# A change to a kernel

A Trainium2 kernel in raw Bass. Each change is traced through the code before it is run; then its result is given, and at the end why.

## The inputs

The reference program's inputs, by name, type and shape:

~~~text
x: float32 [50000, 128]
src: int32 [25000]
dst: int32 [25000]
edge_attr_128: float32 [25000, 128]
L0_gnn_g1: float32 [128]
L0_gnn_b1: float32 [128]
L0_gnn_g2: float32 [128]
L0_gnn_b2: float32 [128]
L0_gnn_eps_gin: float32 []
L0_gnn_Wg1: float32 [128, 128]
L0_gnn_bg1: float32 [128]
L0_gnn_Wg2: float32 [128, 128]
L0_gnn_bg2: float32 [128]
L0_gnn_Wf1: float32 [128, 512]
L0_gnn_bf1: float32 [512]
L0_gnn_Wf2: float32 [512, 128]
L0_gnn_bf2: float32 [128]
~~~

## The kernel

This version passes the check below.

~~~python
from contextlib import ExitStack
import concourse.bass as bass
from concourse import mybir
ALU = mybir.AluOpType
ACT = mybir.ActivationFunctionType
F32 = mybir.dt.float32
I32 = mybir.dt.int32
F32R = mybir.dt.float32r
BF16 = mybir.dt.bfloat16
P = 128
J = 4
BLOCK = P * J
NODE_TURN = 6
EDGE_TURN = 3
EPS = 1e-5
EDGE_LAG = 3
NODE_LAG = 7
SP_LAG = 9
SUMS_AT = 2
LEAD = 3
class Item:
    def __init__(self, value, unroll, k, rows):
        self.value, self.unroll, self.k, self.rows = value, unroll, k, rows
        self.at = value * unroll + k
        self.fixed = isinstance(value, int)
    def slot(self, depth):
        return self.k % depth
    def uses(self, depth):
        return self.value * (self.unroll // depth) + self.k // depth
    def is_number(self, n):
        return self.fixed and self.k == n
class Work:
    def __init__(self, count, tail_rows, unroll):
        self.count, self.tail_rows, self.unroll = count, tail_rows, unroll
    def at_step(self, t):
        def item_of(o):
            if t - o < 0 or t - o >= self.count:
                return None
            return Item(0, self.unroll, t - o, self.tail_rows if t - o == self.count - 1 else P)
        return item_of
    def in_loop(self, n, k):
        return lambda o: Item(n, self.unroll, k - o, P)
def nothing(o):
    return None
def edges_then_nodes(eng, edges, nodes, edge_lag, node_lag, step):
    first, last = 2, (edges.count - 2) // EDGE_TURN
    for t in range(LEAD, first * EDGE_TURN):
        step(nothing, edges.at_step(t), (0, 1), True)
    with eng.Fori(first, last) as n:
        for k in range(EDGE_TURN):
            step(nothing, edges.in_loop(n, k), (0, 1), True)
    for t in range(last * EDGE_TURN, edges.count + edge_lag):
        step(nothing, edges.at_step(t), (0, 1), True)
    first, last = 2, (nodes.count - 1) // NODE_TURN
    for t in range(-1, first * NODE_TURN):
        step(nodes.at_step(t), nothing, (), True)
    with eng.Fori(first, last) as n:
        for k in range(NODE_TURN):
            step(nodes.in_loop(n, k), nothing, (), True)
    for t in range(last * NODE_TURN, nodes.count + node_lag):
        step(nodes.at_step(t), nothing, (), True)
def edges_beside_nodes(eng, edges, nodes, edge_lag, node_lag, step):
    def peeled(t):
        step(nodes.at_step(t), edges.at_step(LEAD + (t + 1) // 2), ((t + 1) % 2,), False)
    first = 2
    last = 2 * (edges.count - 2 - LEAD) // NODE_TURN
    for t in range(-1, first * NODE_TURN):
        peeled(t)
    with eng.Fori(first, last) as n:
        for k in range(NODE_TURN):
            step(nodes.in_loop(n, k), edges.in_loop(n, LEAD + (k + 1) // 2), ((k + 1) % 2,), False)
    for t in range(last * NODE_TURN, nodes.count + node_lag):
        peeled(t)
def reached(eng, sem, value):
    if isinstance(value, int) and value <= 0:
        return
    eng.wait_ge(sem, value)
def gnn_kernel(nc, x, edge_attr, edge_cols, dst_rows, g1, b1, g2, b2, eps_gin,
               Wg1, bg1, Wg2, bg2, Wf1, bf1, Wf2, bf2, out):
    N, D = x.shape
    E = edge_attr.shape[0]
    DF = Wf1.shape[1]
    KF = DF // P
    NB, NC = -(-N // BLOCK), -(-E // BLOCK)
    NB_TAIL, NC_TAIL = (N - (NB - 1) * BLOCK) // J, (E - (NC - 1) * BLOCK) // J
    assert LEAD <= EDGE_LAG
    assert D == P and NB_TAIL * J + (NB - 1) * BLOCK == N and NC_TAIL * J + (NC - 1) * BLOCK == E
    NODES, EDGES = Work(NB, NB_TAIL, NODE_TURN), Work(NC, NC_TAIL, EDGE_TURN)
    ZERO_W = 1024
    ZERO_ROWS = 4096
    AGGR_ROWS = -(-(N + BLOCK) // ZERO_W) * ZERO_W
    aggr = nc.dram_tensor("aggr_sums", (AGGR_ROWS, D), F32, kind="Internal").ap()
    FINE_ROWS = 6 * ZERO_ROWS
    ZERO_PARTS = ([(hi - ZERO_ROWS // 2, hi) for hi in range(AGGR_ROWS, AGGR_ROWS - FINE_ROWS, -ZERO_ROWS // 2)]
                  + [(max(0, hi - ZERO_ROWS), hi) for hi in range(AGGR_ROWS - FINE_ROWS, 0, -ZERO_ROWS)])
    def zeroed_for(c):
        return sum(hi > AGGR_ROWS - (c + 2) * (ZERO_ROWS // 2) for _, hi in ZERO_PARTS)
    with ExitStack() as ctx:
        def sb(name, shape, dt=F32):
            return ctx.enter_context(nc.sbuf_tensor(name, shape, dt))
        def pb(name):
            return ctx.enter_context(nc.psum_tensor(name, [P, J, P], F32))
        def sem(name):
            return ctx.enter_context(nc.semaphore(name))
        def ring_sems(name, depth):
            return [sem(f"{name}{i}") for i in range(depth)]
        ident = sb("ident", [P, P])
        later = sb("later", [P, BLOCK])
        spare = sb("spare", [P, J])
        zeros = sb("zeros", [P, ZERO_W])
        ones = sb("ones", [P, P], BF16)
        ones_col = sb("ones_col", [P, 1])
        minus_half = sb("minus_half", [P, 2 * J])
        g1_row = sb("g1_row", [P, J, D])
        g1e_row = sb("g1e_row", [P, J, D])
        b1_row = sb("b1_row", [P, J, D])
        bias_row = sb("bias_row", [P, 2, D])
        bias_rest = sb("bias_rest", [P, 2, D])
        bias_part = sb("bias_part", [P, 3, 2, D], BF16)
        bias_rows = sb("bias_rows", [P, 2, J, D], BF16)
        eps_col = sb("eps_col", [P, 1])
        b1_col = sb("b1_col", [P, 1])
        b1e_col = sb("b1e_col", [P, 1])
        bg1_col = sb("bg1_col", [P, 1])
        bg1e_col = sb("bg1e_col", [P, 1])
        g2_col = sb("g2_col", [P, 1])
        b2_col = sb("b2_col", [P, 1])
        bf1_col = sb("bf1_col", [P, KF])
        wg1 = sb("wg1", [P, D])
        wg2 = sb("wg2", [P, D])
        wf1 = sb("wf1", [P, DF])
        wf1g = sb("wf1g", [P, DF])
        wf1_high, wf1_low = (sb(f"wf1_{n}", [P, DF], F32R) for n in ("high", "low"))
        bf1e_col = sb("bf1e_col", [P, KF])
        wf2 = sb("wf2", [P, KF, D])
        o_dst = sb("o_dst", [NC, BLOCK], I32)
        o_high, o_low, o_high_limit, o_low_limit, o_above, o_below, o_bad = (
            sb(f"o_{n}", [NC, 1]) for n in ("high", "low", "high_limit", "low_limit", "above", "below", "bad"))
        o_flag = sb("o_flag", [1, 1], I32)
        e_x, e_attr, e_relu, e_z, e_attrb, e_sum, e_msg, e_merged = (
            sb(f"e_{n}", [P, 3, J, D]) for n in ("x", "attr", "relu", "z", "attrb", "sum", "msg", "merged"))
        e_cols = sb("e_cols", [P, 3, 2, J], I32)
        e_dst = sb("e_dst", [P, 3, BLOCK], I32)
        e_dstf, e_toward, e_count, e_extra = (
            sb(f"e_{n}", [P, 3, J]) for n in ("dstf", "toward", "count", "extra"))
        e_minus = sb("e_minus", [P, 3, J])
        e_match = sb("e_match", [P, 3, J * (J + 1) // 2 * P])
        e_index = sb("e_index", [P, 3, J], I32)
        e_stat = sb("e_stat", [P, 3, 2, J, 6])
        e_mom = sb("e_mom", [P, 3, 2, J, 2])
        e_var = sb("e_var", [P, 3, 2, J])
        e_rstd = sb("e_rstd", [P, 3, J])
        e_shift = sb("e_shift", [P, 3, J])
        n_x, n_h, n_x2b = (sb(f"n_{n}", [P, 6, J, D]) for n in ("x", "h", "x2b"))
        n_aggr, n_relu, n_x2 = (sb(f"n_{n}", [P, 3, J, D]) for n in ("aggr", "relu", "x2"))
        n_z, n_zg, n_in, n_z2, n_out = (sb(f"n_{n}", [P, 2, J, D]) for n in ("z", "zg", "in", "z2", "out"))
        n_inT, n_gT = (sb(f"n_{n}", [P, 2, J, P]) for n in ("inT", "gT"))
        n_z2T_high, n_z2T_low = (sb(f"n_z2T_{n}", [P, 2, J, P], F32R) for n in ("high", "low"))
        n_act = sb("n_act", [P, KF, J, P])
        n_stat = sb("n_stat", [P, 6, 2, J, 6])
        n_mom = sb("n_mom", [P, 6, 2, J, 2])
        n_var, n_rstd = (sb(f"n_{n}", [P, 6, 2, J]) for n in ("var", "rstd"))
        n_stat2 = sb("n_stat2", [P, 6, J, 6])
        n_mom2 = sb("n_mom2", [P, 6, J, 2])
        n_shift, n_var2, n_rstd2, n_shift2 = (
            sb(f"n_{n}", [P, 6, J]) for n in ("shift", "var2", "rstd2", "shift2"))
        p_in, p_g, p_gout, p_z2, p_out, p_merged = (
            pb(f"p_{n}") for n in ("in", "g", "gout", "z2", "out", "merged"))
        p_f = [pb(f"p_f{i}") for i in range(2)]
        (s_edge_param, s_node_param, s_const, s_ones, s_eps, s_scaled_params, s_b1g, s_b2f, s_wf1, s_bf1, s_bias, s_zeros, s_part, s_rows,
         s_order_in, s_bounds, s_order, s_bad, s_flag) = (sem(f"s_{n}") for n in (
             "edge_param", "node_param", "const", "ones", "eps", "scaled_params", "b1g", "b2f", "wf1", "bf1", "bias", "zeros", "part", "rows",
             "order_in", "bounds", "order", "bad", "flag"))
        s_zeroed = [sem(f"s_zeroed{i}") for i in range(len(ZERO_PARTS))]
        q_attr, q_cols, q_dst, q_gather, q_scatter = (
            ring_sems(f"q_{n}", 3) for n in ("attr", "cols", "dst", "gather", "scatter"))
        (s_ecopy, s_etoward, s_estat, s_emom, s_eminus, s_erelu, s_estatu, s_emomu, s_evar0, s_evar, s_erstd,
         s_eshift, s_ez, s_ezg, s_eattrb, s_esum, s_emsg, s_ematch, s_eextra, s_eindex, s_emm, s_emerged) = (
            sem(f"s_e{n}") for n in (
                "copy", "toward", "stat", "mom", "minus", "relu", "statu", "momu", "var0", "var", "rstd",
                "shift", "z", "zg", "attrb", "sum", "msg", "match", "extra", "index", "mm", "merged"))
        q_x, q_aggr, q_out = ring_sems("q_x", 6), ring_sems("q_aggr", 3), ring_sems("q_out", 2)
        (s_nstat, s_nmom, s_nrelu, s_nstatu, s_nmomu, s_nvar0, s_nvar, s_nrstd, s_nshift, s_nz, s_nh,
         s_nzg, s_nin, s_tin, s_inT, s_g, s_gT, s_gout, s_x2, s_stat2, s_mom2, s_var2, s_rstd2,
         s_shift2, s_x2b, s_z2, s_tz2, s_z2T, s_z2T_low, s_f, s_act, s_fout, s_nout) = (
            sem(f"s_n{n}") for n in (
                "stat", "mom", "relu", "statu", "momu", "var0", "var", "rstd", "shift", "z", "h",
                "zg", "in", "tin", "inT", "g", "gT", "gout", "x2", "stat2", "mom2", "var2", "rstd2",
                "shift2", "x2b", "z2", "tz2", "z2T", "z2T_low", "f", "act", "fout", "out"))
        def rows_of(dram, item, work):
            if item.is_number(work.count - 1):
                start = 0
            else:
                start = item.value * (-item.unroll * BLOCK * D) + (dram.shape[0] - BLOCK * (item.k + 1)) * D
            return dram.rearrange("n d -> (n d)")[bass.ds(start, item.rows * J * D)].rearrange(
                "(p j d) -> p j d", j=J, d=D)
        def row(vector, times=None):
            if times is None:
                return vector.unsqueeze(0).to_broadcast([P, D])
            return vector.unsqueeze(0).unsqueeze(0).to_broadcast([P, times, D])
        EDGE_PARAMS = [(g1_row[:], row(g1, J)), (b1_row[:], row(b1, J))]
        NODE_PARAMS = [
            (bias_row[:, 0], row(bg2)), (bias_row[:, 1], row(bf2)),
            (eps_col[:], eps_gin.unsqueeze(0).to_broadcast([P, 1])),
            (b1_col[:], b1.unsqueeze(1)), (bg1_col[:], bg1.unsqueeze(1)),
            (g2_col[:], g2.unsqueeze(1)), (b2_col[:], b2.unsqueeze(1)),
            (bf1_col[:], bf1.rearrange("(k p) -> p k", p=P)),
            (wg1[:], Wg1), (wg2[:], Wg2), (wf1[:], Wf1),
            (wf2[:], Wf2.rearrange("(k p) d -> p k d", p=P)),
        ]
        SCATTERED = 16 * J
        MATCH_AT = [sum(J - i for i in range(a)) * P for a in range(J)]
        def first_chunks(step, *times):
            for t in times:
                step(nothing, EDGES.at_step(t), (0, 1), False)
        def branch(eng, edge_lag, node_lag, step):
            eng.wait_ge(s_flag, 1)
            unordered = eng.alloc_register("unordered")
            eng.reg_load(unordered, o_flag[0:1, 0:1])
            with eng.If_eq(unordered, 0):
                edges_beside_nodes(eng, EDGES, NODES, edge_lag, node_lag, step)
            with eng.Else():
                edges_then_nodes(eng, EDGES, NODES, edge_lag, node_lag, step)
        block = ctx.enter_context(nc.Block())
        @block.sync
        def _(sp):
            count_registers = [sp.alloc_register(f"count{i}") for i in range(2)]
            def counts(item, *values):
                if item.fixed:
                    return values
                for register, v in zip(count_registers, values):
                    sp.reg_mov(register, v)
                sp.wait_ge(s_flag, 1)
                return count_registers[0:len(values)]
            def zero_parts_begun(t):
                return 2 if t < 0 else min(len(ZERO_PARTS), 5 + t + max(0, t - 4))
            def set_to_zero(parts):
                for part in parts:
                    lo, hi = ZERO_PARTS[part]
                    a = (hi - lo) * D // P // ZERO_W
                    sp.dma_start(aggr[lo:hi, :].rearrange("(p a r) d -> p a (r d)", p=P, a=a),
                                 zeros[:].unsqueeze(1).to_broadcast([P, a, ZERO_W])).then_inc(s_zeroed[part], 16)
            def load_ends(c):
                s = c.slot(3)
                cols = edge_cols.rearrange("n a -> (n a)")[bass.ds(
                    c.value * (c.unroll * BLOCK * 2) + c.k * BLOCK * 2,
                    c.rows * 2 * J)].rearrange("(p a) -> p a", p=c.rows)
                destinations = dst_rows.rearrange("c i -> (c i)")[bass.ds(
                    c.value * (c.unroll * BLOCK) + c.k * BLOCK, BLOCK)]
                before, gathered = counts(c, c.at - 2, c.uses(3) * 16 * J)
                reached(sp, s_ematch, before)
                reached(sp, s_eindex, before)
                reached(sp, s_etoward, before)
                reached(sp, q_gather[s], gathered)
                sp.dma_start(e_cols[0:c.rows, s].rearrange("p a j -> p (a j)"), cols).then_inc(q_cols[s], 16)
                sp.dma_start(e_dst[:, s, :], destinations.unsqueeze(0).to_broadcast([P, BLOCK])
                             ).then_inc(q_dst[s], 16)
            def load_x(b):
                rows = rows_of(x, b, NODES)
                before, = counts(b, b.at - 5)
                reached(sp, s_x2b, before)
                sp.dma_start(n_x[0:b.rows, b.slot(6)], rows).then_inc(q_x[b.slot(6)], 16)
            def step(node, edge, halves, apart):
                if (c := edge(0)) is not None and apart and c.is_number(LEAD):
                    set_to_zero(range(zero_parts_begun(0), len(ZERO_PARTS)))
                if 0 in halves and (c := edge(0)) is not None:
                    s = c.slot(3)
                    attributes = rows_of(edge_attr, c, EDGES)
                    before, = counts(c, c.at - 2)
                    reached(sp, s_eattrb, before)
                    sp.dma_start(e_attr[0:c.rows, s], attributes).then_inc(q_attr[s], 16)
                if 1 in halves and (c := edge(-1)) is not None:
                    load_ends(c)
                if (b := node(SP_LAG)) is not None:
                    rows = rows_of(out, b, NODES)
                    finished, = counts(b, b.at + 1)
                    sp.wait_ge(s_nout, finished)
                    sp.dma_start(rows, n_out[0:b.rows, b.slot(2)]).then_inc(q_out[b.slot(2)], 16)
                if (b := node(SUMS_AT)) is not None:
                    sums = rows_of(aggr[0:N, :], b, NODES)
                    before, scattered = counts(b, b.at - 2, SCATTERED * (b.value + b.k // 6 + 1))
                    if not apart:
                        sp.wait_ge(q_scatter[(b.k // 2) % 3], scattered)
                    elif b.is_number(0):
                        for q in range(3):
                            sp.wait_ge(q_scatter[q], SCATTERED * len(range(q, NC, 3)))
                    reached(sp, s_nin, before)
                    sp.dma_start(n_aggr[0:b.rows, b.slot(3)], sums).then_inc(q_aggr[b.slot(3)], 16)
                if (b := node(-1)) is not None:
                    load_x(b)
                if (b := node(0)) is not None and b.fixed and not apart:
                    set_to_zero(range(zero_parts_begun(b.k), zero_parts_begun(b.k + 1)))
            load_ends(EDGES.at_step(0)(0))
            first_chunks(step, 0)
            sp.dma_start(o_dst[:], dst_rows).then_inc(s_order_in, 16)
            for to, frm in EDGE_PARAMS:
                sp.dma_start(to, frm).then_inc(s_edge_param, 16)
            first_chunks(step, *range(1, LEAD - 1))
            with nc.allow_non_contiguous_dma(reason="vectors as columns"):
                for to, frm in NODE_PARAMS:
                    sp.dma_start(to, frm).then_inc(s_node_param, 16)
            sp.wait_ge(s_zeros, 1)
            set_to_zero(range(zero_parts_begun(-1)))
            first_chunks(step, LEAD - 1)
            set_to_zero(range(zero_parts_begun(-1), zero_parts_begun(0)))
            branch(sp, 0, SP_LAG, step)
            for q in range(2):
                sp.wait_ge(q_out[q], 16 * len(range(q, NB, 2)))
        @block.gpsimd
        def _(pool):
            nc.gpsimd.memset(ident[:], 0.0).then_inc(s_const, 1)
            nc.gpsimd.memset(later[:], 1.0).then_inc(s_const, 1)
            nc.gpsimd.memset(minus_half[:], -0.5).then_inc(s_const, 1)
            nc.gpsimd.iota(spare[:], [[P, J]], base=N, channel_multiplier=1,
                           allow_small_or_imprecise_dtypes=True).then_inc(s_const, 1)
            nc.gpsimd.iota(o_high_limit[:], [[0, 1]], base=N, channel_multiplier=-2 * BLOCK,
                           allow_small_or_imprecise_dtypes=True).then_inc(s_const, 1)
            nc.gpsimd.iota(o_low_limit[:], [[0, 1]], base=AGGR_ROWS - ZERO_ROWS, channel_multiplier=-ZERO_ROWS // 2,
                           allow_small_or_imprecise_dtypes=True).then_inc(s_const, 1)
            pool.wait_ge(s_const, 6)
            nc.gpsimd.affine_select(out=ident[:], in_=ident[:], compare_op=ALU.not_equal, fill=1.0,
                                    base=0, pattern=[[-1, P]], channel_multiplier=1).then_inc(s_const, 1)
            nc.gpsimd.affine_select(out=later[:, 0:P], in_=later[:, 0:P], compare_op=ALU.is_ge, fill=0.0,
                                    base=0, pattern=[[1, P]], channel_multiplier=-1).then_inc(s_const, 1)
            last_node, last_sum, bound = (pool.alloc_register(n) for n in ("last_node", "last_sum", "bound"))
            pool.reg_mov(last_node, N - 2)
            pool.reg_mov(last_sum, AGGR_ROWS - 2)
            def gather(c):
                r, s = c.rows, c.slot(3)
                pool.wait_ge(q_cols[s], 16 * (c.uses(3) + 1))
                reached(pool, s_erelu, c.at - 2)
                pool.reg_add(bound, last_node, 1)
                for j in range(J):
                    nc.gpsimd.indirect_dma_start(
                        out=e_x[0:r, s, j, :], out_offset=None, in_=x,
                        in_offset=bass.IndirectOffsetOnAxis(ap=e_cols[0:r, s, 0, j:j + 1], axis=0),
                        bounds_check=bound,
                    ).then_inc(q_gather[s], 16)
            LAST_ZEROED = LEAD + NODE_TURN - 1 - EDGE_LAG
            def step(node, edge, halves, apart):
                if (b := node(1)) is not None:
                    r, s = b.rows, b.slot(6)
                    pool.wait_ge(s_nvar, b.at + 1)
                    nc.gpsimd.tensor_tensor(n_rstd[0:r, s], n_var[0:r, s],
                                            minus_half[0:r].rearrange("p (a j) -> p a j", j=J),
                                            ALU.pow).then_inc(s_nrstd, 1)
                if (b := node(4)) is not None:
                    r, s = b.rows, b.slot(6)
                    pool.wait_ge(s_var2, b.at + 1)
                    nc.gpsimd.tensor_tensor(n_rstd2[0:r, s], n_var2[0:r, s], minus_half[0:r, 0:J],
                                            ALU.pow).then_inc(s_rstd2, 1)
                if 0 in halves and (c := edge(0)) is not None:
                    gather(c)
                if 0 in halves and (c := edge(2)) is not None:
                    r, s = c.rows, c.slot(3)
                    if c.is_number(0):
                        pool.wait_ge(s_edge_param, 16 * len(EDGE_PARAMS))
                    pool.wait_ge(q_attr[s], 16 * (c.uses(3) + 1))
                    reached(pool, s_esum, c.at - 2)
                    nc.gpsimd.tensor_tensor(e_attrb[0:r, s], e_attr[0:r, s], b1_row[0:r],
                                            ALU.add).then_inc(s_eattrb, 1)
                    pool.wait_ge(s_evar, c.at + 1)
                    nc.gpsimd.tensor_tensor(e_rstd[0:r, s], e_var[0:r, s, 1], minus_half[0:r, 0:J],
                                            ALU.pow).then_inc(s_erstd, 1)
                if 1 in halves and (c := edge(3)) is not None:
                    r, s = c.rows, c.slot(3)
                    pool.wait_ge(s_emerged, c.at + 1)
                    pool.wait_ge(s_eindex, c.at + 1)
                    if c.fixed and apart and c.k == 0:
                        for q in s_zeroed:
                            pool.wait_ge(q, 16)
                    if c.fixed and not apart and c.k < LAST_ZEROED:
                        for q in s_zeroed[zeroed_for(c.k - 1) if c.k else 0:zeroed_for(c.k)]:
                            pool.wait_ge(q, 16)
                    if c.fixed and not apart and c.k == LAST_ZEROED:
                        for q in s_zeroed[zeroed_for(c.k - 1):]:
                            pool.wait_ge(q, 16)
                    if not c.is_number(0):
                        pool.wait_ge(q_scatter[(c.k - 1) % 3], SCATTERED * (c.value + (c.k - 1) // 3 + 1))
                    pool.reg_add(bound, last_sum, 1)
                    for j in range(J):
                        nc.gpsimd.indirect_dma_start(
                            out=aggr, out_offset=bass.IndirectOffsetOnAxis(
                                ap=e_index[0:r, s, j:j + 1], axis=0),
                            in_=e_merged[0:r, s, j, :], in_offset=None,
                            bounds_check=bound, compute_op=ALU.add,
                        ).then_inc(q_scatter[s], 16)
            first_chunks(step, *range(LEAD))
            branch(pool, EDGE_LAG, 4, step)
        @block.scalar
        def _(act):
            def per_row(to, of, scale, shift, rows):
                for j in range(J):
                    last = nc.scalar.activation(to[0:rows, j, :], of[0:rows, j, :], ACT.Identity,
                                                scale=scale[0:rows, j:j + 1],
                                                bias=shift[0:rows, j:j + 1])
                return last
            def gelu(b, k):
                act.wait_ge(s_f, b.at * KF + (k + 1))
                if k == 0:
                    reached(act, s_fout, b.at)
                nc.scalar.activation(n_act[:, k, :, 0:b.rows], p_f[k % 2][:, :, 0:b.rows],
                                     ACT.Gelu, bias=bf1e_col[:, k:k + 1]).then_inc(s_act, 1)
            def hidden(b):
                act.wait_ge(s_g, b.at + 1)
                reached(act, s_gout, b.at - 1)
                nc.scalar.activation(n_gT[:, b.slot(2), :, 0:b.rows], p_g[:, :, 0:b.rows], ACT.Relu,
                                     bias=bg1e_col[:, 0:1]).then_inc(s_gT, 1)
            def step(node, edge, halves, apart):
                for k in range(max(KF, J)):
                    if k < KF and (b := node(6)) is not None:
                        gelu(b, k)
                    if k < J and (b := node(2)) is not None:
                        if k == 0:
                            act.wait_ge(s_nrstd, b.at + 1)
                            reached(act, s_x2, b.at - 5)
                        r = b.rows
                        last = nc.scalar.activation(n_h[0:r, b.slot(6), k, :], n_relu[0:r, b.slot(3), k, :],
                                                    ACT.Identity, scale=n_rstd[0:r, b.slot(6), 0, k:k + 1])
                        if k == J - 1:
                            last.then_inc(s_nh, 1)
                    if k == 1 and (b := node(3)) is not None:
                        hidden(b)
                if 0 in halves and (c := edge(3)) is not None:
                    act.wait_ge(s_esum, c.at + 1)
                    reached(act, s_emm, c.at - 2)
                    nc.scalar.activation(e_msg[0:c.rows, c.slot(3)], e_sum[0:c.rows, c.slot(3)],
                                         ACT.Relu).then_inc(s_emsg, 1)
                if (b := node(5)) is not None:
                    act.wait_ge(s_tz2, b.at + 1)
                    reached(act, s_f, (b.at - 1) * KF)
                    nc.scalar.activation(n_z2T_high[:, b.slot(2), :, 0:b.rows], p_z2[:, :, 0:b.rows],
                                         ACT.Identity).then_inc(s_z2T, 1)
                if (b := node(2)) is not None:
                    act.wait_ge(s_tin, b.at + 1)
                    reached(act, s_g, b.at - 1)
                    nc.scalar.activation(n_inT[:, b.slot(2), :, 0:b.rows], p_in[:, :, 0:b.rows],
                                         ACT.Identity).then_inc(s_inT, 1)
                if 1 in halves and (c := edge(2)) is not None:
                    act.wait_ge(s_eshift, c.at + 1)
                    reached(act, s_ezg, c.at - 2)
                    per_row(e_z[:, c.slot(3)], e_relu[:, c.slot(3)], e_rstd[:, c.slot(3)],
                            e_shift[:, c.slot(3)], c.rows).then_inc(s_ez, 1)
                if 1 in halves and (c := edge(3)) is not None:
                    act.wait_ge(s_emm, c.at + 1)
                    if not (c.fixed and c.k < 3):
                        act.wait_ge(q_scatter[c.slot(3)], SCATTERED * c.uses(3))
                    nc.scalar.activation(e_merged[0:c.rows, c.slot(3)], p_merged[0:c.rows],
                                         ACT.Identity).then_inc(s_emerged, 1)
                if (b := node(1)) is not None:
                    act.wait_ge(s_nshift, b.at + 1)
                    reached(act, s_nzg, b.at - 1)
                    per_row(n_z[:, b.slot(2)], n_relu[:, b.slot(3)], n_rstd[:, b.slot(6), 1],
                            n_shift[:, b.slot(6)], b.rows).then_inc(s_nz, 1)
                if (b := node(4)) is not None:
                    act.wait_ge(s_shift2, b.at + 1)
                    reached(act, s_tz2, b.at - 1)
                    per_row(n_z2[:, b.slot(2)], n_x2[:, b.slot(3)], n_rstd2[:, b.slot(6)],
                            n_shift2[:, b.slot(6)], b.rows).then_inc(s_z2, 1)
                if 0 in halves and (c := edge(1)) is not None:
                    r, s = c.rows, c.slot(3)
                    act.wait_ge(s_eminus, c.at + 1)
                    reached(act, s_ez, c.at - 2)
                    for j in range(J):
                        last = nc.scalar.activation(e_relu[0:r, s, j, :], e_x[0:r, s, j, :], ACT.Relu,
                                                    bias=e_minus[0:r, s, j:j + 1])
                    last.then_inc(s_erelu, 1)
            first_chunks(step, *range(LEAD))
            act.wait_ge(s_bias, 1)
            act.wait_ge(s_bf1, 1)
            branch(act, EDGE_LAG, 6, step)
        @block.vector
        def _(dve):
            nc.vector.memset(zeros[:], 0.0).then_inc(s_zeros, 1)
            nc.vector.memset(ones[:], 1.0).then_inc(s_ones, 1)
            nc.vector.memset(ones_col[:], 1.0).then_inc(s_ones, 1)
            nc.vector.memset(bias_rows[:], 0.0).then_inc(s_rows, 1)
            dve.wait_ge(s_order_in, 16)
            nc.vector.tensor_reduce(o_high[:], o_dst[:], mybir.AxisListType.X, ALU.max).then_inc(s_bounds, 1)
            nc.vector.tensor_reduce(o_low[:], o_dst[:], mybir.AxisListType.X, ALU.min).then_inc(s_bounds, 1)
            dve.wait_ge(s_bounds, 2)
            dve.wait_ge(s_const, 6)
            nc.vector.tensor_tensor(o_above[:], o_high[:], o_high_limit[:], ALU.is_ge).then_inc(s_order, 1)
            nc.vector.tensor_tensor(o_below[:], o_low[:], o_low_limit[:], ALU.is_lt).then_inc(s_order, 1)
            dve.wait_ge(s_order, 2)
            nc.vector.tensor_tensor(o_bad[:], o_above[:], o_below[:], ALU.add).then_inc(s_order, 1)
            dve.wait_ge(s_bad, 1)
            nc.vector.tensor_copy(o_flag[:], p_in[0:1, 0, 0:1]).then_inc(s_flag, 1)
            def prepare_parameters():
                dve.wait_ge(s_node_param, 16 * len(NODE_PARAMS))
                nc.vector.tensor_scalar(eps_col[:], eps_col[:], 1.0, None, ALU.add).then_inc(s_eps, 1)
                dve.wait_ge(s_eps, 1)
                nc.vector.tensor_scalar(b1e_col[:], b1_col[:], eps_col[:, 0:1], None, ALU.mult).then_inc(s_scaled_params, 1)
                nc.vector.tensor_scalar(wf1g[:], wf1[:], g2_col[:, 0:1], None, ALU.mult).then_inc(s_wf1, 1)
                nc.vector.tensor_scalar(g1e_row[:], g1_row[:], eps_col[:, 0:1], None, ALU.mult).then_inc(s_scaled_params, 1)
                nc.vector.tensor_copy(bias_part[:, 0], bias_row[:]).then_inc(s_part, 1)
                dve.wait_ge(s_wf1, 1)
                nc.vector.tensor_copy(wf1_high[:], wf1g[:]).then_inc(s_wf1, 1)
                dve.wait_ge(s_part, 1)
                nc.vector.tensor_tensor(bias_rest[:], bias_row[:], bias_part[:, 0], ALU.subtract).then_inc(s_part, 1)
                dve.wait_ge(s_part, 2)
                nc.vector.tensor_copy(bias_part[:, 1], bias_rest[:]).then_inc(s_part, 1)
                dve.wait_ge(s_part, 3)
                nc.vector.tensor_tensor(bias_row[:], bias_rest[:], bias_part[:, 1], ALU.subtract).then_inc(s_part, 1)
                dve.wait_ge(s_part, 4)
                nc.vector.tensor_copy(bias_part[:, 2], bias_row[:]).then_inc(s_part, 1)
                dve.wait_ge(s_part, 5)
                dve.wait_ge(s_rows, 1)
                for i in range(3):
                    for j in range(J):
                        last = nc.vector.tensor_copy(bias_rows[32 * i:32 * i + 1, :, j, :],
                                                     bias_part[32 * i:32 * i + 1, i])
                last.then_inc(s_rows, 1)
                dve.wait_ge(s_b1g, 1)
                dve.wait_ge(s_wf1, 2)
                nc.vector.tensor_tensor(wf1_low[:], wf1g[:], wf1_high[:], ALU.subtract).then_inc(s_wf1, 1)
                dve.wait_ge(s_b2f, 1)
                nc.vector.tensor_tensor(bf1e_col[:], p_f[0][:, :, 0], bf1_col[:], ALU.add).then_inc(s_bf1, 1)
                nc.vector.tensor_tensor(bg1e_col[:], p_g[:, 0, 0:1], bg1_col[:], ALU.add).then_inc(s_bias, 1)
            dve.wait_ge(s_const, 8)
            def stats(to, of, rows, done):
                for j in range(J):
                    last = nc.vector.bn_stats(to[0:rows, j, :], of[0:rows, j, :])
                last.then_inc(done, 1)
            def moments(to, of, rows, done):
                for j in range(J):
                    last = nc.vector.bn_aggr(to[0:rows, j, :], of[0:rows, j, :])
                last.then_inc(done, 1)
            def centred_relu(to, of, mom, rows, done):
                for j in range(J):
                    last = nc.vector.tensor_scalar(to[0:rows, j, :], of[0:rows, j, :], mom[0:rows, j, 0:1],
                                                   0.0, ALU.subtract, ALU.max)
                last.then_inc(done, 1)
            def first_variance(var, mom, rows, done):
                nc.vector.tensor_scalar(var[0:rows, 0, :], mom[0:rows, 0, :, 1], EPS, None, ALU.add).then_inc(done, 1)
            def second_variance(var, mom, rows, first, at, done):
                dve.wait_ge(first, at + 1)
                nc.vector.scalar_tensor_tensor(var[0:rows, 1, :], var[0:rows, 0, :], EPS,
                                               mom[0:rows, 1, :, 1], ALU.mult, ALU.add).then_inc(done, 1)
            def shift(node):
                if (b := node(1)) is not None:
                    r, s = b.rows, b.slot(6)
                    dve.wait_ge(s_nrstd, b.at + 1)
                    nc.vector.scalar_tensor_tensor(n_shift[0:r, s], n_mom[0:r, s, 1, :, 0], -1.0, n_rstd[0:r, s, 1],
                                                   ALU.mult, ALU.mult).then_inc(s_nshift, 1)
            def shift2(node):
                if (b := node(4)) is not None:
                    r, s = b.rows, b.slot(6)
                    dve.wait_ge(s_rstd2, b.at + 1)
                    nc.vector.scalar_tensor_tensor(n_shift2[0:r, s], n_mom2[0:r, s, :, 0], -1.0, n_rstd2[0:r, s],
                                                   ALU.mult, ALU.mult).then_inc(s_shift2, 1)
            def z2_low(node):
                if (b := node(5)) is not None:
                    dve.wait_ge(s_z2T, b.at + 1)
                    reached(dve, s_f, (b.at - 1) * KF)
                    nc.vector.tensor_tensor(n_z2T_low[:, b.slot(2), :, 0:b.rows], p_z2[:, :, 0:b.rows],
                                            n_z2T_high[:, b.slot(2), :, 0:b.rows],
                                            ALU.subtract).then_inc(s_z2T_low, 1)
            def relu_stats(node):
                if (b := node(0)) is not None:
                    dve.wait_ge(s_nrelu, b.at + 1)
                    stats(n_stat[:, b.slot(6), 1], n_relu[:, b.slot(3)], b.rows, s_nstatu)
            def relu_stats_done(node):
                if (b := node(0)) is not None:
                    dve.wait_ge(s_nstatu, b.at + 1)
            def relu_moments(node):
                if (b := node(0)) is not None:
                    moments(n_mom[:, b.slot(6), 1], n_stat[:, b.slot(6), 1], b.rows, s_nmomu)
            def first_variance_of(node):
                if (b := node(0)) is not None:
                    dve.wait_ge(s_nmomu, b.at + 1)
                    first_variance(n_var[:, b.slot(6)], n_mom[:, b.slot(6)], b.rows, s_nvar0)
            def second_variance_of(node):
                if (b := node(0)) is not None:
                    second_variance(n_var[:, b.slot(6)], n_mom[:, b.slot(6)], b.rows, s_nvar0, b.at, s_nvar)
            def first_half(c, node):
                if c is not None:
                    s, r = c.slot(3), c.rows
                    dve.wait_ge(q_gather[s], 16 * J * (c.uses(3) + 1))
                    stats(e_stat[:, s, 0], e_x[:, s], r, s_estat)
                relu_stats(node)
                if c is not None:
                    dve.wait_ge(s_estat, c.at + 1)
                    nc.vector.tensor_copy(e_dstf[0:r, s], e_cols[0:r, s, 1, :]).then_inc(s_ecopy, 1)
                    moments(e_mom[:, s, 0], e_stat[:, s, 0], r, s_emom)
                    dve.wait_ge(s_ecopy, c.at + 1)
                    nc.vector.tensor_tensor(e_toward[0:r, s], spare[0:r], e_dstf[0:r, s],
                                            ALU.subtract).then_inc(s_etoward, 1)
                    dve.wait_ge(s_emom, c.at + 1)
                    if (b := node(0)) is not None:
                        dve.wait_ge(s_nstatu, b.at + 1)
                    nc.vector.tensor_scalar(e_minus[0:r, s], e_mom[0:r, s, 0, :, 0], -1.0, None,
                                            ALU.mult).then_inc(s_eminus, 1)
                if c is None:
                    relu_stats_done(node)
                    shift(node)
                relu_moments(node)
                if c is not None:
                    shift(node)
                shift2(node)
                z2_low(node)
                first_variance_of(node)
                if c is not None:
                    dve.wait_ge(q_dst[s], 16 * (c.uses(3) + 1))
                    reached(dve, s_emm, c.at - 2)
                    for a in range(J):
                        w = (J - a) * P
                        last = nc.vector.scalar_tensor_tensor(
                            e_match[0:r, s, MATCH_AT[a]:MATCH_AT[a] + w], e_dst[0:r, s, a * P:BLOCK],
                            e_dstf[0:r, s, a:a + 1], later[0:r, 0:w], ALU.is_equal, ALU.mult,
                            accum_out=e_count[0:r, s, a:a + 1])
                    last.then_inc(s_ematch, 1)
                second_variance_of(node)
            def edge_shift(c):
                if c is not None:
                    r, s = c.rows, c.slot(3)
                    dve.wait_ge(s_erstd, c.at + 1)
                    reached(dve, s_ez, c.at - 2)
                    nc.vector.scalar_tensor_tensor(e_shift[0:r, s], e_mom[0:r, s, 1, :, 0], -1.0, e_rstd[0:r, s],
                                                   ALU.mult, ALU.mult).then_inc(s_eshift, 1)
            def second_half(c, ending, node):
                if c is not None:
                    s, r = c.slot(3), c.rows
                    dve.wait_ge(s_erelu, c.at + 1)
                    stats(e_stat[:, s, 1], e_relu[:, s], r, s_estatu)
                relu_stats(node)
                if c is not None:
                    dve.wait_ge(s_ematch, c.at + 1)
                    dve.wait_ge(s_etoward, c.at + 1)
                    dve.wait_ge(s_estatu, c.at + 1)
                    if (b := node(0)) is not None:
                        dve.wait_ge(s_nstatu, b.at + 1)
                    nc.vector.scalar_tensor_tensor(e_extra[0:r, s], e_count[0:r, s], 1.5, e_toward[0:r, s],
                                                   ALU.is_gt, ALU.mult).then_inc(s_eextra, 1)
                    moments(e_mom[:, s, 1], e_stat[:, s, 1], r, s_emomu)
                    relu_moments(node)
                    if not (c.fixed and c.k < 3):
                        dve.wait_ge(q_scatter[s], SCATTERED * c.uses(3))
                    dve.wait_ge(s_eextra, c.at + 1)
                    nc.vector.tensor_tensor(e_index[0:r, s], e_dstf[0:r, s], e_extra[0:r, s],
                                            ALU.add).then_inc(s_eindex, 1)
                    dve.wait_ge(s_emomu, c.at + 1)
                    first_variance(e_var[:, s], e_mom[:, s], r, s_evar0)
                if c is None:
                    relu_stats_done(node)
                shift(node)
                if c is None:
                    relu_moments(node)
                shift2(node)
                z2_low(node)
                first_variance_of(node)
                if c is not None:
                    second_variance(e_var[:, s], e_mom[:, s], r, s_evar0, c.at, s_evar)
                second_variance_of(node)
                if ending is not None:
                    s, r = ending.slot(3), ending.rows
                    if ending.is_number(0):
                        dve.wait_ge(s_edge_param, 16 * len(EDGE_PARAMS))
                    dve.wait_ge(s_ez, ending.at + 1)
                    reached(dve, s_emsg, ending.at - 2)
                    nc.vector.tensor_tensor(e_sum[0:r, s], e_z[0:r, s], g1_row[0:r], ALU.mult).then_inc(s_ezg, 1)
                    dve.wait_ge(s_ezg, ending.at + 1)
                    dve.wait_ge(s_eattrb, ending.at + 1)
                    nc.vector.tensor_tensor(e_sum[0:r, s], e_sum[0:r, s], e_attrb[0:r, s],
                                            ALU.add).then_inc(s_esum, 1)
            def step(node, edge, halves, apart):
                first, third, fifth = node(0), node(2), node(4)
                if (b := fifth) is not None:
                    r, s = b.rows, b.slot(6)
                    dve.wait_ge(s_gout, b.at + 1)
                    dve.wait_ge(s_nh, b.at + 1)
                    reached(dve, s_z2, b.at - 2)
                    nc.vector.tensor_tensor(n_x2[0:r, b.slot(3)], p_gout[0:r], n_h[0:r, s],
                                            ALU.add).then_inc(s_x2, 1)
                if (b := third) is not None:
                    r = b.rows
                    dve.wait_ge(s_nz, b.at + 1)
                    nc.vector.tensor_tensor(n_zg[0:r, b.slot(2)], n_z[0:r, b.slot(2)], g1e_row[0:r],
                                            ALU.mult).then_inc(s_nzg, 1)
                if (b := first) is not None:
                    dve.wait_ge(q_x[b.slot(6)], 16 * (b.uses(6) + 1))
                    stats(n_stat[:, b.slot(6), 0], n_x[:, b.slot(6)], b.rows, s_nstat)
                if (b := third) is not None:
                    r = b.rows
                    dve.wait_ge(s_nzg, b.at + 1)
                    dve.wait_ge(q_aggr[b.slot(3)], 16 * (b.uses(3) + 1))
                    reached(dve, s_tin, b.at - 1)
                    nc.vector.tensor_tensor(n_in[0:r, b.slot(2)], n_zg[0:r, b.slot(2)], n_aggr[0:r, b.slot(3)],
                                            ALU.add).then_inc(s_nin, 1)
                if (b := node(7)) is not None:
                    r = b.rows
                    dve.wait_ge(s_fout, b.at + 1)
                    if not (b.fixed and b.k < 2):
                        dve.wait_ge(q_out[b.slot(2)], 16 * b.uses(2))
                    nc.vector.tensor_tensor(n_out[0:r, b.slot(2)], p_out[0:r], n_x2b[0:r, b.slot(6)],
                                            ALU.add).then_inc(s_nout, 1)
                if (b := first) is not None:
                    dve.wait_ge(s_nstat, b.at + 1)
                if (b := fifth) is not None:
                    dve.wait_ge(s_x2, b.at + 1)
                    stats(n_stat2[:, b.slot(6)], n_x2[:, b.slot(3)], b.rows, s_stat2)
                if (b := first) is not None:
                    moments(n_mom[:, b.slot(6), 0], n_stat[:, b.slot(6), 0], b.rows, s_nmom)
                if (b := fifth) is not None:
                    r, s = b.rows, b.slot(6)
                    dve.wait_ge(s_stat2, b.at + 1)
                    nc.vector.tensor_tensor(n_x2b[0:r, s], n_x2[0:r, b.slot(3)], n_x[0:r, s],
                                            ALU.add).then_inc(s_x2b, 1)
                    moments(n_mom2[:, s], n_stat2[:, s], r, s_mom2)
                if (b := first) is not None:
                    dve.wait_ge(s_nmom, b.at + 1)
                    reached(dve, s_nh, b.at - 2)
                    centred_relu(n_relu[:, b.slot(3)], n_x[:, b.slot(6)], n_mom[:, b.slot(6), 0], b.rows, s_nrelu)
                if (b := fifth) is not None:
                    r, s = b.rows, b.slot(6)
                    dve.wait_ge(s_mom2, b.at + 1)
                    nc.vector.tensor_scalar(n_var2[0:r, s], n_mom2[0:r, s, :, 1], EPS, None,
                                            ALU.add).then_inc(s_var2, 1)
                if 0 in halves or not halves:
                    first_half(edge(1), node)
                    if 0 in halves:
                        edge_shift(edge(2))
                if 1 in halves:
                    second_half(edge(1), edge(2), node)
            first_chunks(step, *range(LEAD))
            prepare_parameters()
            dve.wait_ge(s_scaled_params, 2)
            branch(dve, EDGE_LAG, NODE_LAG, step)
        @block.tensor
        def _(pe):
            pe.wait_ge(s_order, 3)
            pe.wait_ge(s_ones, 2)
            nc.tensor.matmul(p_in[0:1, 0, 0:1], o_bad[:], ones_col[0:NC, :], start=True, stop=True).then_inc(s_bad, 1)
            pe.wait_ge(s_scaled_params, 1)
            nc.tensor.matmul(p_g[:, 0, 0:1], wg1[:], b1e_col[:], start=True, stop=True).then_inc(s_b1g, 1)
            for k in range(KF):
                last = nc.tensor.matmul(p_f[0][:, k, 0:1], wf1[:, k * P:(k + 1) * P], b2_col[:], start=True, stop=True)
            last.then_inc(s_b2f, 1)
            pe.wait_ge(s_bias, 1)
            pe.wait_ge(s_wf1, 3)
            pe.wait_ge(s_const, 8)
            pe.wait_ge(s_rows, 2)
            def add_bias(to, which):
                nc.tensor.matmul(to[:], ones[:], bias_rows[:, which], start=True, stop=False,
                                 skip_group_check=True)
            def first_product(b, ks):
                for k in ks:
                    reached(pe, s_act, b.at * KF + k - 1)
                    products = ((wf1_low, n_z2T_high), (wf1_high, n_z2T_low), (wf1_high, n_z2T_high))
                    for i, (weights, z2T) in enumerate(products):
                        last = nc.tensor.matmul(p_f[k % 2][:, :, 0:b.rows], weights[:, k * P:(k + 1) * P],
                                                z2T[:, b.slot(2), :, 0:b.rows], start=(i == 0), stop=(i == 2))
                    last.then_inc(s_f, 1)
            def step(node, edge, halves, apart):
                third, fourth, sixth, seventh = node(2), node(3), node(5), node(6)
                if (b := seventh) is not None:
                    pe.wait_ge(s_z2T_low, b.at + 1)
                    first_product(b, (0, 1))
                if (b := fourth) is not None:
                    pe.wait_ge(s_inT, b.at + 1)
                    reached(pe, s_gT, b.at)
                    nc.tensor.matmul(p_g[:, :, 0:b.rows], wg1[:], n_inT[:, b.slot(2), :, 0:b.rows],
                                     start=True, stop=True).then_inc(s_g, 1)
                if (b := seventh) is not None:
                    first_product(b, (2, 3))
                if (b := fourth) is not None:
                    reached(pe, s_x2, b.at)
                    add_bias(p_gout, 0)
                    pe.wait_ge(s_gT, b.at + 1)
                    for j in range(J):
                        last = nc.tensor.matmul(p_gout[0:b.rows, j, :], n_gT[:, b.slot(2), j, 0:b.rows], wg2[:],
                                                start=False, stop=True, skip_group_check=True)
                    last.then_inc(s_gout, 1)
                if (b := sixth) is not None:
                    pe.wait_ge(s_z2, b.at + 1)
                    reached(pe, s_z2T_low, b.at)
                    for j in range(J):
                        last = nc.tensor.transpose(p_z2[:, j, 0:b.rows], n_z2[0:b.rows, b.slot(2), j, :],
                                                   ident[0:b.rows, 0:b.rows])
                    last.then_inc(s_tz2, 1)
                if (b := third) is not None:
                    pe.wait_ge(s_nin, b.at + 1)
                    reached(pe, s_inT, b.at)
                    for j in range(J):
                        last = nc.tensor.transpose(p_in[:, j, 0:b.rows], n_in[0:b.rows, b.slot(2), j, :],
                                                   ident[0:b.rows, 0:b.rows])
                    last.then_inc(s_tin, 1)
                if (b := seventh) is not None:
                    reached(pe, s_nout, b.at)
                    add_bias(p_out, 1)
                    for k in range(KF):
                        pe.wait_ge(s_act, b.at * KF + (k + 1))
                        for j in range(J):
                            last = nc.tensor.matmul(p_out[0:b.rows, j, :], n_act[:, k, j, 0:b.rows], wf2[:, k, :],
                                                    start=False, stop=(k == KF - 1), skip_group_check=True)
                    last.then_inc(s_fout, 1)
                if 0 in halves and (c := edge(3)) is not None:
                    s, r = c.slot(3), c.rows
                    pe.wait_ge(s_ematch, c.at + 1)
                    pe.wait_ge(s_emsg, c.at + 1)
                    reached(pe, s_emerged, c.at)
                    for i in range(J):
                        for a in range(i + 1):
                            m = MATCH_AT[a] + (i - a) * P
                            last = nc.tensor.matmul(p_merged[0:r, i, :], e_match[0:r, s, m:m + r],
                                                    e_msg[0:r, s, a, :], start=(a == 0), stop=(a == i))
                    last.then_inc(s_emm, 1)
            branch(pe, EDGE_LAG, 6, step)
_WEIGHTS = ["g1", "b1", "g2", "b2", "eps_gin", "Wg1", "bg1", "Wg2", "bg2", "Wf1", "bf1", "Wf2", "bf2"]
def kernel(**inputs):
    import numpy as _np
    import concourse.bacc as _bacc
    from concourse import mybir as _mybir
    from concourse.bass_utils import run_bass_kernel_spmd as _run
    x = _np.ascontiguousarray(inputs["x"])
    attr = _np.ascontiguousarray(inputs["edge_attr_128"])
    edges = attr.shape[0]
    short = edges % BLOCK
    def in_chunks(a, fill):
        a = _np.asarray(a)
        first = _np.pad(a[:short], (0, BLOCK - short), constant_values=fill).reshape(1, BLOCK)
        return _np.concatenate([a[short:].reshape(-1, BLOCK)[::-1], first]).reshape(-1, P, J)
    src, dst = in_chunks(inputs["src"], 0), in_chunks(inputs["dst"], -1)
    arrays = {"in_x": x, "in_attr": attr,
              "in_edge_cols": _np.ascontiguousarray(_np.stack([src, dst], 2).reshape(-1, 2 * J)),
              "in_dst_rows": _np.ascontiguousarray(dst.transpose(0, 2, 1).reshape(-1, BLOCK))}
    for name in _WEIGHTS:
        arrays[f"in_{name}"] = _np.ascontiguousarray(inputs[f"L0_gnn_{name}"])
    arrays["in_eps_gin"] = arrays["in_eps_gin"].reshape(1)
    nc = _bacc.Bacc("TRN2", target_bir_lowering=False, num_devices=1)
    args = [nc.dram_tensor(n, a.shape, _mybir.dt.from_np(a.dtype), kind="ExternalInput").ap()
            for n, a in arrays.items()]
    out = nc.dram_tensor("out_dram", x.shape, _mybir.dt.float32, kind="ExternalOutput").ap()
    gnn_kernel(nc, *args, out)
    r = _run(nc, [arrays], core_ids=[0])
    return r.results[0]["out_dram"]
~~~

## The check

Each version is built for the chip and then run in the instruction-level simulator with its race detector on. The run must end, and the outputs must be finite and agree with the reference within bounds. A version can fail by a data race, a semaphore race, a deadlock, NaN or inf, wrong values, a read of memory that it has not written, or a refusal by the build. The simulator fills memory that was never written with NaN and refuses most reads of bytes that still belong to an earlier tile. The race detector takes semaphore waits and drains, with what follows from them, as order. Queue order serves between TensorE's matmuls and transposes, except in the row-tile case below; on another engine it does not order a compute instruction's write after an earlier compute instruction's read, whatever the distance. It also counts as data races, when nothing orders them, two engines on one PSUM bank and 32-partition quadrant, reads included; two matmuls from different row tiles of one tiling mode into one bank and quadrant; and two Pool instructions in which different Q7 cores both read or both write the same 16 partitions, the cores being counted from each operand's start partition. A wait on an engine's compute instruction covers its earlier compute instructions. Most reads of SBUF or PSUM bytes last written under another tensor's name are refused, padding included.

## Change 1, to the kernel above

~~~diff
--- before.py
+++ after.py
@@ -436,17 +436,17 @@
                     reached(act, s_g, b.at - 1)
                     nc.scalar.activation(n_inT[:, b.slot(2), :, 0:b.rows], p_in[:, :, 0:b.rows],
                                          ACT.Identity).then_inc(s_inT, 1)
-                if 1 in halves and (c := edge(2)) is not None:
-                    act.wait_ge(s_eshift, c.at + 1)
-                    reached(act, s_ezg, c.at - 2)
-                    per_row(e_z[:, c.slot(3)], e_relu[:, c.slot(3)], e_rstd[:, c.slot(3)],
-                            e_shift[:, c.slot(3)], c.rows).then_inc(s_ez, 1)
                 if 1 in halves and (c := edge(3)) is not None:
                     act.wait_ge(s_emm, c.at + 1)
                     if not (c.fixed and c.k < 3):
                         act.wait_ge(q_scatter[c.slot(3)], SCATTERED * c.uses(3))
                     nc.scalar.activation(e_merged[0:c.rows, c.slot(3)], p_merged[0:c.rows],
                                          ACT.Identity).then_inc(s_emerged, 1)
+                if 1 in halves and (c := edge(2)) is not None:
+                    act.wait_ge(s_eshift, c.at + 1)
+                    reached(act, s_ezg, c.at - 2)
+                    per_row(e_z[:, c.slot(3)], e_relu[:, c.slot(3)], e_rstd[:, c.slot(3)],
+                            e_shift[:, c.slot(3)], c.rows).then_inc(s_ez, 1)
                 if (b := node(1)) is not None:
                     act.wait_ge(s_nshift, b.at + 1)
                     reached(act, s_nzg, b.at - 1)
@@ -624,6 +624,7 @@
                     dve.wait_ge(s_erelu, c.at + 1)
                     stats(e_stat[:, s, 1], e_relu[:, s], r, s_estatu)
                 relu_stats(node)
+                edge_shift(ending)
                 if c is not None:
                     dve.wait_ge(s_ematch, c.at + 1)
                     dve.wait_ge(s_etoward, c.at + 1)
@@ -718,8 +719,6 @@
                                             ALU.add).then_inc(s_var2, 1)
                 if 0 in halves or not halves:
                     first_half(edge(1), node)
-                    if 0 in halves:
-                        edge_shift(edge(2))
                 if 1 in halves:
                     second_half(edge(1), edge(2), node)
             first_chunks(step, *range(LEAD))
~~~

### Trace

1. Hunk 1, ScalarE `step`: the `e_merged` copy (reads `p_merged`; waits `s_emm`, `q_scatter`; increments `s_emerged`) now precedes the `e_z` activations (wait `s_eshift`, `s_ezg`; increment `s_ez`). Hunk 2, VectorE `second_half`: adds `edge_shift(ending)` after `relu_stats(node)`; it reads `e_mom`, `e_rstd`, writes `e_shift`, waits `s_erstd`, `s_ez`, increments `s_eshift`. Hunk 3: removes `edge_shift(edge(2))` from the half-0 branch, formerly run after `first_half` and before `second_half`. No shape or index changes.

2. Does the half-1 item match the old half-0 item? In `edges_beside_nodes`, t=-1 gives edge base LEAD+0 with half 0, and t=0 gives LEAD+(1)//2 = LEAD with half 1. Both address the same chunk, so every chunk keeps exactly one shift. In `first_chunks` and the apart branch, halves are (0, 1), so one step does both. The count of `s_eshift` increments is unchanged.

3. Are the moved shift's inputs ready? `e_rstd` is covered by `dve.wait_ge(s_erstd, c.at + 1)`. `e_mom[:, s, 1]` of edge(2) was written in the previous step's `second_half`, whose `dve.wait_ge(s_emomu, c.at + 1)` stands before the variance. The write of `e_shift` is protected by `reached(dve, s_ez, c.at - 2)`. Operands are the same SBUF ones, on the same engine. Data is sound.

4. Does the ScalarE swap of hunk 1 block by itself? For edge(3), `s_emm` needs PE, which waits `s_ematch`, `s_emsg` and the earlier `s_emerged`. `s_emsg` of edge(3) is issued in half 0, earlier in the same ScalarE step or in the step before. The scatter wait concerns chunk c-3, which Pool handled three steps back. None of these needs `e_z` of the current edge(2). At LEAD steps 0..2, edge(3) is None, so the copy is absent there. The swap closes with those lines.

5. Does the new position of the shift form a cycle with ScalarE? VectorE in `second_half` now runs `dve.wait_ge(s_erelu, c.at + 1)` for edge(1), then the stats, then the shift for edge(2). In a two-half ScalarE step the order is: `e_z` of edge(2), which starts with `act.wait_ge(s_eshift, c.at + 1)`, and only at the end of the step the edge(1) block ending in `last.then_inc(s_erelu, 1)`. Both queues issue in order and a wait holds what follows it, so this needs running by hand.

6. The prologue runs `first_chunks(step, *range(LEAD))`, that is t=0, 1, 2, with halves (0, 1).
   - t=0: edge(0)=0, edge(1) and edge(2) None. ScalarE and VectorE do nothing; Pool gathers chunk 0.
   - t=1: edge(1)=0, edge(2) None. ScalarE waits `s_eminus` >= 1, supplied by `first_half`, then makes `s_erelu` = 1. VectorE's `second_half` waits `s_erelu` >= 1, and `edge_shift(None)` does nothing. `s_evar` reaches 1.
   - t=2: edge(1)=1, edge(2)=0. ScalarE first meets `act.wait_ge(s_eshift, 1)`; `s_eshift` is 0. VectorE does `first_half` of chunk 1, making `s_eminus` = 2, and then `second_half` starts with `s_erelu` >= 2; `s_erelu` is 1.

7. Who else could raise either semaphore? `s_eshift` is incremented only in `edge_shift`, which stands behind VectorE's `s_erelu` >= 2. `s_erelu` is incremented only in ScalarE's edge(1) block, which stands behind `s_eshift` >= 1. Pool raises `s_erstd` to 1 at t=2 without trouble, but that does not release either side. Formerly the shift came between `first_half` and `second_half`, ahead of the `s_erelu` wait, so the chain ran through.

8. Is the cycle dependent on data or branch? It occurs in the prologue, before `branch`, with at least three chunks; `EDGES.at_step` returns None only past `count`, and `edges_beside_nodes` presumes many chunks. In the beside branch alone, half 0 issues `s_erelu` a step before half 1 waits `s_eshift`, so that arrangement would have run, but it is never reached. No schedule escapes, since both orders are fixed on their own engines.

9. Weighing: the data hazards checked in steps 3 and 4 close. The two waits of t=2 form a closed cycle between ScalarE and VectorE on every schedule, before any output is written. The forecast is a deadlock, in the third prologue step.

Verdict before the run: it deadlocks (chance of passing: 2 in 100).

### Result

The version deadlocked.

~~~text
DeadlockException: Deadlock detected!
simulate(): machine quiescent with 39 timeline(s) still parked — deadlock:
  core 0 I-1108: parked on SemWait { wait: SyncWait { sync_type: semaphore, id: 162, ant_name: Some("s_evar"), wait_mode: sem_ge_imm, wait_value: Some(2), wait_reg: None }, receive_overhead_ns: 35 }
  core 0 I-1985: parked on SemWait { wait: SyncWait { sync_type: semaphore, id: 164, ant_name: Some("s_eshift"), wait_mode: sem_ge_imm, wait_value: Some(1), wait_reg: None }, receive_overhead_ns: 8 }
  core 0 I-4617: parked on SemWait { wait: SyncWait { sync_type: semaphore, id: 158, ant_name: Some("s_erelu"), wait_mode: sem_ge_imm, wait_value: Some(2), wait_reg: None }, receive_overhead_ns: 7 }
[cut]
~~~

## Trying a fix

Steps 5 to 7 found it. I-1985 is ScalarE's `s_eshift` wait for 1 at t=2, I-4617 is VectorE's `s_erelu` wait for 2, and the `s_evar` wait for 2 (I-1108) follows. The shift must precede the `s_erelu` wait; the start of `second_half` keeps it in half 1.

~~~diff
--- before.py
+++ after.py
@@ -620,4 +620,5 @@
                                                    ALU.mult, ALU.mult).then_inc(s_eshift, 1)
             def second_half(c, ending, node):
+                edge_shift(ending)
                 if c is not None:
                     s, r = c.slot(3), c.rows
@@ -625,5 +626,4 @@
                     stats(e_stat[:, s, 1], e_relu[:, s], r, s_estatu)
                 relu_stats(node)
-                edge_shift(ending)
                 if c is not None:
                     dve.wait_ge(s_ematch, c.at + 1)
~~~

In a two-half step the shift again stands between `first_half` and the `s_erelu` wait, so ScalarE passes `s_eshift` and reaches `e_relu`. In a half-1 step, Pool made `s_erstd` one step before, and `e_mom` is already waited for. The remaining risk is hunk 1's earlier `e_merged` copy: its `s_emm` needs only `s_emsg`, `s_ematch` and older events, and its scatter is three chunks old. Neither looks like closing another cycle or losing an ordering. Chance of passing: 93 in 100.

The patched version passed the check.

The pass confirms that the cycle is gone and that hunk 1's `e_merged` order runs together with it; hunk 1 was not tested alone, and the patched version was not run on a chip. The patch cures the fault and adds no wait. It gives up one part of the change: the shift no longer stands behind the `s_erelu` wait and `relu_stats(node)`, though it stays in half 1. The try says that the shift must precede the `s_erelu` wait; that is stricter than need be. Moving ScalarE's edge(1) block, which ends in `last.then_inc(s_erelu, 1)`, ahead of its `e_z` block would break the same cycle with the shift left where the change put it, because that block waits only `s_eminus`, raised in `first_half`, and an older `s_ez`. That was not run.

## Why change 1 failed

The deciding rule comes from the code and the message: a wait holds everything behind it on its own queue. The Trainium skill's TensorE page calls the ScalarE and VectorE queues strict FIFO. The original kernel was protected by calling `edge_shift(edge(2))` before `second_half`. A chip would hang too, because no increment outside the cycle can free either wait; that was not run.

The trace in hindsight. The forecast was right. Steps 5 to 7 decided it: both orders were set out, and each semaphore's only source was placed behind the other wait. The message confirms the two awaited values; it does not print what the semaphores held.

Step 8 is false in one phrase and narrower than need be in another. "`EDGES.at_step` returns None only past `count`": the code also returns None for `t - o < 0`, which is what makes edge(2) None at t=1. "with at least three chunks" is narrower than need be: chunks 0 and 1 alone give the cycle at t=2, so two suffice. The distances in steps 3 and 4 ("the previous step's", "three steps back") hold only where one step runs both halves; in the beside branch they are two and six steps.

The printed code settles step 7's claim that no other source raises either semaphore, and the result agrees with it. Step 4's finding that hunk 1 does not block fits the patched version's pass, with the shift moved as well. Step 8's remark that the beside branch alone would have run with the shift behind the `s_erelu` wait was not run: the patched version puts the shift ahead of it.

To carry over. When a block that raises a semaphore moves past a wait on its own engine, write out the other engine's order in the same step and check that the awaited increment does not stand behind a wait for the moved block. Do this for the prologue steps that run both halves together as well as for the steady loop.
